# A change to a kernel

A Trainium2 kernel in Tile. Each change is traced through the code before it is run; then its result is given, and at the end why.

## The inputs

From the reference program:

~~~python
kernel_name = 'mk_seq_preln_d1_jaxref_r4_bfeaa9'
_drawn_inputs = setup_inputs
def setup_inputs(seed: int=0):
    np.random.seed(seed)
    _w = jnp.asarray
    def _L0_attn_setup():
        import jax, jax.numpy as jnp
        import numpy as np
        from jax import lax
        DIM = 256
        B, N = (4, 1024)
        def _rmsnorm(x, gamma):
            scale = jnp.asarray(x.shape[-1], x.dtype) ** 0.5
            norm = jnp.sqrt(jnp.sum(x * x, axis=-1, keepdims=True))
            return x / jnp.maximum(norm, 1e-12) * scale * gamma
        key = jax.random.key(seed)
        k1, k2 = jax.random.split(key)
        x = jax.random.normal(k1, (B, N, DIM), dtype=jnp.float32)
        w_qkva = jax.random.normal(k2, (3 * DIM, DIM), dtype=jnp.float32) * DIM ** (-0.5)
        gamma = jnp.ones((DIM,), dtype=jnp.float32)
        return {'x': x, 'w_qkva': w_qkva, 'gamma': gamma}
    _L0_attn_in = _L0_attn_setup()
    def _L0_ffn_setup():
        import jax, jax.numpy as jnp
        import numpy as np
        D_MODEL = 256
        HIDDEN = 1024
        NUM_ROUTED = 7
        TOP_K = 2
        def _swiglu(x_flat, wg, wu, wd):
            g = jnp.einsum('nd,edh->enh', x_flat, wg)
            u = jnp.einsum('nd,edh->enh', x_flat, wu)
            h = jax.nn.silu(g) * u
            return jnp.einsum('enh,ehd->end', h, wd)
        key = jax.random.key(seed)
        ks = jax.random.split(key, 8)
        s = 0.02
        return {'x': jax.random.normal(ks[0], (4, 512, D_MODEL), jnp.float32), 'router_w': jax.random.normal(ks[1], (NUM_ROUTED, D_MODEL), jnp.float32) * s, 'w_gate': jax.random.normal(ks[2], (NUM_ROUTED, D_MODEL, HIDDEN), jnp.float32) * s, 'w_up': jax.random.normal(ks[3], (NUM_ROUTED, D_MODEL, HIDDEN), jnp.float32) * s, 'w_down': jax.random.normal(ks[4], (NUM_ROUTED, HIDDEN, D_MODEL), jnp.float32) * s, 'sw_gate': jax.random.normal(ks[5], (1, D_MODEL, HIDDEN), jnp.float32) * s, 'sw_up': jax.random.normal(ks[6], (1, D_MODEL, HIDDEN), jnp.float32) * s, 'sw_down': jax.random.normal(ks[7], (1, HIDDEN, D_MODEL), jnp.float32) * s}
    _L0_ffn_in = _L0_ffn_setup()
    _d = {'L0_attn_x': _L0_attn_in['x'], 'L0_attn_w_qkva': _L0_attn_in['w_qkva'], 'L0_attn_gamma': _L0_attn_in['gamma'], 'L0_ffn_router_w': _L0_ffn_in['router_w'], 'L0_ffn_w_gate': _L0_ffn_in['w_gate'], 'L0_ffn_w_up': _L0_ffn_in['w_up'], 'L0_ffn_w_down': _L0_ffn_in['w_down'], 'L0_ffn_sw_gate': _L0_ffn_in['sw_gate'], 'L0_ffn_sw_up': _L0_ffn_in['sw_up'], 'L0_ffn_sw_down': _L0_ffn_in['sw_down']}
    _x0 = _d['L0_attn_x']
    _d['L0_attn_x'] = jax.random.normal(jax.random.fold_in(jax.random.key(seed), 1), (4, 1024, 256), dtype=_x0.dtype)
    del _x0
    return _d
def setup_inputs(seed=0):
    import zlib
    import numpy as np
    out = dict(_drawn_inputs(seed))
    spreads = {'L0_attn_gamma': (1.0, 0.2)}
    factors = {'L0_ffn_router_w': 4.691,
     'L0_ffn_w_gate': 3.991,
     'L0_ffn_w_up': 3.944,
     'L0_ffn_w_down': 3.948,
     'L0_ffn_sw_gate': 2.85,
     'L0_ffn_sw_up': 2.817,
     'L0_ffn_sw_down': 2.818}
    for name, (base, spread) in spreads.items():
        noise = np.random.default_rng([zlib.crc32(name.encode()), seed]).standard_normal(out[name].shape)
        drawn = base * np.exp(spread * noise) if base else spread * noise
        out[name] = jnp.asarray(drawn.astype(out[name].dtype))
    for name, factor in factors.items():
        out[name] = (out[name] * factor).astype(out[name].dtype)
    return out
~~~

## The kernel

This version passes the check below.

~~~python
from collections import deque
from contextlib import ExitStack
import concourse.bass as bass
import concourse.tile as tile
from concourse import mybir
from concourse.bass import ts
from concourse.masks import make_identity, make_upper_triangular
from concourse._compat import with_exitstack
FP = mybir.dt.float32
AF = mybir.ActivationFunctionType
ALU = mybir.AluOpType
AX = mybir.AxisListType
P = 128
LN_EPS = 1e-5
NORM2_MIN = 1e-24
@with_exitstack
def kernel_body(
    ctx: ExitStack,
    tc: tile.TileContext,
    x: bass.AP,
    w_qkva: bass.AP,
    gamma: bass.AP,
    router_w: bass.AP,
    w_gate: bass.AP,
    w_up: bass.AP,
    w_down: bass.AP,
    sw_gate: bass.AP,
    sw_up: bass.AP,
    sw_down: bass.AP,
    out: bass.AP,
):
    nc = tc.nc
    B, S, D = x.shape
    E, _, F = w_gate.shape
    ND = D // P
    NF = F // P
    NO = w_qkva.shape[0] // P
    TB = 512
    NT = TB // P
    BPB = S // TB
    NBLK = B * BPB
    NTILE = NBLK * NT
    EARLY = 5
    LAG = 4
    LA, NA = 512, 14
    LB, NB = 256, 5
    LC, NC = 128, 6
    NS = 1
    SLOTS = NA * LA + NB * LB + NC * LC
    NU = 2 * B * S // LC // 2
    places = [(b, j) for j in range(BPB) for b in range(B)]
    x_t = x.rearrange("b (j t p) d -> b j p t d", p=P, t=NT)
    out_t = out.rearrange("b (j t p) d -> b j p t d", p=P, t=NT)
    const = ctx.enter_context(tc.tile_pool(name="const", bufs=1))
    res = ctx.enter_context(tc.tile_pool(name="res", bufs=1))
    work = ctx.enter_context(tc.tile_pool(name="work", bufs=2))
    small = ctx.enter_context(tc.tile_pool(name="small", bufs=2))
    hp = ctx.enter_context(tc.tile_pool(name="hp", bufs=16))
    blk = ctx.enter_context(tc.tile_pool(name="blk", bufs=12))
    wp = ctx.enter_context(tc.tile_pool(name="wp", bufs=2))
    sp = ctx.enter_context(tc.tile_pool(name="sp", bufs=NF // 2))
    ps_mm = ctx.enter_context(tc.tile_pool(name="ps_mm", bufs=6, space=bass.MemoryType.PSUM))
    ps_o = ctx.enter_context(tc.tile_pool(name="ps_o", bufs=2, space=bass.MemoryType.PSUM))
    ordered = {mybir.EngineType.PE, mybir.EngineType.DVE, mybir.EngineType.Activation, mybir.EngineType.SP}
    ctx.enter_context(tc.manual_schedule(engines=ordered))
    xs = tc.dram_tile([SLOTS, D], FP, name="xs")
    ys = tc.dram_tile([SLOTS, D], FP, name="ys")
    FH = F // 2
    NP = NF // 2
    sums_of = tc.dram_tile([(E + 1) * NP, P, 4 * 2 * P], FP, name="sums_of")
    acc = [res.tile([P, NT, D], FP, tag=f"acc{s}", name=f"acc{s}") for s in range(NBLK)]
    xnT = [None] * NBLK
    full = [P, NTILE, E]
    oh = [res.tile(full, FP, tag=f"oh{k}", name=f"oh{k}") for k in range(2)]
    wt = [res.tile([P, NTILE], FP, tag=f"wt{k}", name=f"wt{k}") for k in range(2)]
    lg = res.tile(full, FP, tag="lg", name="lg")
    pre = res.tile(full, FP, tag="pre", name="pre")
    tot = res.tile([P, E, NTILE], FP, tag="tot", name="tot")
    mv2 = res.tile([P, NTILE, 2], FP, tag="mv2", name="mv2")
    roots = res.tile([P, NBLK + 2, 2 * NT], FP, tag="roots", name="roots")
    rstd = {}
    def load_x(s):
        b, j = places[s]
        nc.sync.dma_start(out=acc[s], in_=x_t[b, j])
    for t in range(NT):
        queue = nc.sync if t % 2 == 0 else nc.scalar
        queue.dma_start(out=acc[0][:, t, :], in_=x_t[0, 0][:, t, :])
    gam = const.tile([ND, P], FP, tag="gam", name="gam")
    nc.scalar.dma_start(out=gam, in_=gamma.rearrange("(c p) -> c p", p=P))
    wq = [blk.tile([P, NO // 2, D], FP, tag="blk", name=f"wq{k}") for k in range(2)]
    for k in range(2):
        nc.sync.dma_start(
            out=wq[k], in_=w_qkva.rearrange("(k o p) d -> k p o d", k=2, p=P)[k]
        )
    rw = work.tile([E, D], FP, tag="row", name="rw", bufs=8)
    nc.scalar.dma_start(out=rw, in_=router_w)
    for s in range(1, 4):
        load_x(s)
    def two_matrices(name, gate, up):
        t = wp.tile([P, 2, ND, F], FP, tag="wgu", name=f"wgu{name}")
        for k, w in enumerate((gate, up)):
            nc.sync.dma_start(out=t[:, k], in_=w.rearrange("(c p) f -> p c f", p=P))
        return t
    def third_matrix(name, down):
        t = wp.tile([P, NF, D], FP, tag="wd", name=f"wd{name}")
        nc.sync.dma_start(out=t, in_=down.rearrange("(c p) f -> p c f", p=P))
        return t
    shared = [two_matrices("_s", sw_gate[0], sw_up[0]), third_matrix("_s", sw_down[0])]
    for s in range(4, NBLK):
        load_x(s)
    ident = const.tile([P, P], FP, tag="ident", name="ident")
    make_identity(nc, ident)
    zero = const.tile([P, 1, D], FP, tag="zero", name="zero")
    nc.gpsimd.memset(zero, 0.0)
    zeros = nc.sync.dma_start(
        out=xs.rearrange("(p r) d -> p r d", p=P), in_=zero.to_broadcast([P, SLOTS // P, D])
    )
    nc.sync.dma_start(
        out=ys[SLOTS - (NC - NS) * LC :, :].rearrange("(p r) d -> p r d", p=P),
        in_=zero.to_broadcast([P, NC - NS, D]),
    )
    below = const.tile([P, P], FP, tag="below", name="below")
    make_upper_triangular(nc, below, val=1.0, diag=False)
    ones = const.tile([P, P], FP, tag="ones", name="ones")
    nc.gpsimd.memset(ones, 1.0)
    prio = const.tile([P, E], FP, tag="prio", name="prio")
    for e in range(E):
        nc.gpsimd.memset(prio[:, e : e + 1], float(E - e))
    step_i = const.tile([P, NU], mybir.dt.int32, tag="step_i", name="step_i")
    nc.gpsimd.iota(step_i, pattern=[[1, NU]], base=0, channel_multiplier=0)
    step = const.tile([P, NU], FP, tag="step", name="step")
    nc.gpsimd.tensor_copy(step, step_i)
    going = const.tile([P, E, NTILE], FP, tag="going", name="going")
    nc.gpsimd.memset(going, 1.0)
    nc.gpsimd.memset(going[:, :, 0:1], 0.0)
    def stats(s, mv, which):
        for t in range(NT):
            st = small.tile([P, 6], FP, tag="st", name=f"st{which}_{s}_{t}", bufs=4)
            nc.vector.bn_stats(st, acc[s][:, t, :])
            nc.vector.bn_aggr(mv[:, t, :], st)
    def normalized(s, t, mv, scale, which):
        xn = work.tile([P, D], FP, tag="row", name=f"xn{which}_{s}_{t}", bufs=8)
        nc.vector.tensor_scalar(
            xn, acc[s][:, t, :], mv[:, t, 0:1], scale[:, t : t + 1], ALU.subtract, ALU.mult
        )
        return xn
    def transposed(xn, s, which):
        dst = blk.tile([P, ND, TB], FP, tag="blk", name=f"T{which}_{s}")
        pts = [ps_mm.tile([P, TB], FP, tag="mm", name=f"pt{which}_{s}_{c}") for c in range(ND)]
        for t in range(NT):
            for c in range(ND):
                nc.tensor.transpose(pts[c][:, ts(t, P)], xn[t][:, ts(c, P)], ident)
        for c in range(ND):
            nc.scalar.copy(dst[:, c, :], pts[c])
        return dst
    xn1, hT, xn2, made, last = {}, {}, {}, {}, {}
    mv1 = {}
    def stats1(s):
        mv1[s] = small.tile([P, NT, 2], FP, tag="mv1", name=f"mv1_{s}", bufs=3)
        stats(s, mv1[s], 1)
    def norm(two, one):
        n = max(one - 2, 0) if one is not None else two
        root = roots[:, n if two is not None else NBLK + one]
        if two is not None:
            nc.vector.tensor_scalar_add(root[:, :NT], mv2[:, ts(two, NT), 1], LN_EPS)
        if one is not None:
            v = mv1[one][:, :, 1]
            nc.vector.tensor_scalar(root[:, NT:], v, LN_EPS, NORM2_MIN / D, ALU.add, ALU.mult)
            nc.vector.tensor_tensor(root[:, NT:], root[:, NT:], v, ALU.max)
        at = slice(0 if two is not None else NT, 2 * NT if one is not None else NT)
        nc.vector.reciprocal(root[:, at], root[:, at])
        nc.scalar.activation(root[:, at], root[:, at], AF.Sqrt)
        if two is not None:
            rstd[two] = root[:, :NT]
            mv = mv2[:, ts(two, NT), :]
            xn2[two] = [normalized(two, t, mv, rstd[two], 2) for t in range(NT)]
        if one is not None:
            xn1[one] = [normalized(one, t, mv1[one], root[:, NT:], 1) for t in range(NT)]
    def turn1(s):
        hT[s] = transposed(xn1.pop(s), s, 1)
    def qkva(s, c):
        b, j = places[s]
        ps = {}
        for k, part in ((2, "a"), (1, "kv"), (0, "q")):
            ps[part] = ps_mm.tile([P, TB], FP, tag="mm", name=f"{part}_{s}_{c}")
            for kc in range(ND):
                nc.tensor.matmul(
                    ps[part],
                    lhsT=wqT[:, kc, ts(k * ND + c, P)],
                    rhs=hT[s][:, kc, :],
                    start=(kc == 0),
                    stop=(kc == ND - 1),
                )
        a = hp.tile([P, TB], FP, tag="h", name=f"a_{s}_{c}")
        nc.scalar.activation(a, ps["a"], AF.Sigmoid)
        y = hp.tile([P, TB], FP, tag="h", name=f"y_{s}_{c}")
        nc.vector.tensor_tensor_scan(
            y, a, ps["kv"], 0.0 if j == 0 else last[b, c], ALU.mult, ALU.add
        )
        qy = hp.tile([P, TB], FP, tag="h", name=f"qy_{s}_{c}")
        nc.vector.tensor_mul(qy, ps["q"], y)
        if j + 1 < BPB:
            last[b, c] = const.tile([P, 1], FP, tag=f"last{b}_{c}", name=f"last{b}_{c}")
            nc.vector.tensor_copy(last[b, c], y[:, TB - 1 : TB])
        made[s, c] = qy
    def residual(s, c):
        qy = made.pop((s, c))
        pt = ps_o.tile([P, NT, P], FP, tag="o", name=f"pt_y{s}_{c}")
        for t in range(NT):
            nc.tensor.transpose(pt[:, t, :], qy[:, ts(t, P)], ident)
        nc.vector.tensor_add(acc[s][:, :, ts(c, P)], pt, acc[s][:, :, ts(c, P)])
    def stats2(s):
        stats(s, mv2[:, ts(s, NT), :], 2)
    def turn2(s):
        xnT[s] = transposed(xn2.pop(s), s, 2)
    def logits(s):
        pl = ps_o.tile([P, NT, E], FP, tag="o", name=f"pl_{s}")
        for t in range(NT):
            for c in range(ND):
                nc.tensor.matmul(
                    pl[:, t, :],
                    lhsT=xnT[s][:, c, ts(t, P)],
                    rhs=rwT[:, c, :],
                    start=(c == 0),
                    stop=(c == ND - 1),
                )
        nc.vector.tensor_copy(lg[:, ts(s, NT), :], pl)
    def weight_sums(e):
        w = shared[0] if e == E else two_matrices(f"_sum{e}", w_gate[e], w_up[e])
        kept = []
        for p in range(NP):
            t = sp.tile([P, 4, 2, P], FP, tag="s", name=f"s_sum{e}_{p}")
            lo, hi = ts(p, P), slice(FH + p * P, FH + (p + 1) * P)
            a11, a12 = w[:, :, 0, lo], w[:, :, 1, lo]
            a21, a22 = w[:, :, 0, hi], w[:, :, 1, hi]
            s1, s2, s3, s4 = (t[:, k] for k in range(4))
            nc.gpsimd.tensor_tensor(s1, a21, a22, ALU.add)
            nc.gpsimd.tensor_tensor(s3, a11, a21, ALU.subtract)
            nc.gpsimd.tensor_tensor(s2, s1, a11, ALU.subtract)
            nc.gpsimd.tensor_tensor(s4, a12, s2, ALU.subtract)
            nc.sync.dma_start(
                out=sums_of[e * NP + p], in_=t.rearrange("p k m f -> p (k m f)")
            )
            kept.append(t)
        return kept
    def route(g, first, n):
        at = slice(first, first + n)
        part = [P, n, E]
        prio_b = prio.unsqueeze(1).broadcast_to(part)
        def largest(logits, k):
            m = small.tile([P, n], FP, tag=f"m{k}", name=f"m{k}_{g}")
            nc.vector.tensor_reduce(m, logits, AX.X, ALU.max)
            hot = oh[k][:, at, :]
            nc.vector.tensor_tensor(hot, logits, m.unsqueeze(2).broadcast_to(part), ALU.is_equal)
            nc.vector.tensor_mul(hot, hot, prio_b)
            mp = small.tile([P, n], FP, tag=f"mp{k}", name=f"mp{k}_{g}")
            nc.vector.tensor_reduce(mp, hot, AX.X, ALU.max)
            nc.vector.tensor_tensor(hot, hot, mp.unsqueeze(2).broadcast_to(part), ALU.is_equal)
            return m, hot
        m1, oh1 = largest(lg[:, at, :], 0)
        rest = small.tile(part, FP, tag="rest", name=f"rest_{g}")
        nc.vector.scalar_tensor_tensor(rest, oh1, -3.0e38, lg[:, at, :], ALU.mult, ALU.add)
        yield
        m2, oh2 = largest(rest, 1)
        dm = small.tile([P, n], FP, tag="dm", name=f"dm_{g}")
        nc.vector.tensor_sub(dm, m1, m2)
        nc.scalar.activation(wt[0][:, at], dm, AF.Sigmoid)
        nc.scalar.activation(wt[1][:, at], dm, AF.Sigmoid, scale=-1.0)
        both = small.tile(part, FP, tag="both", name=f"both_{g}")
        nc.vector.tensor_add(both, oh1, oh2)
        yield
        yield
        for what, lhsT in (("pre", below), ("tot", ones)):
            ps = ps_o.tile(part, FP, tag="o", name=f"p{what}_{g}")
            nc.tensor.matmul(ps, lhsT=lhsT, rhs=both, start=True, stop=True)
            if what == "pre":
                nc.vector.tensor_copy(pre[:, at, :], ps)
            else:
                nc.vector.tensor_copy(tot[:, :, at].rearrange("p e t -> p t e"), ps)
    def row(name, shape=None):
        shape = shape or [P, E]
        if shape[0] == P and len(shape) == 3 and shape[1] * shape[2] > D // 4:
            return work.tile(shape, FP, tag="row", name=name, bufs=8)
        return small.tile(shape, FP, tag=name, name=name, bufs=1)
    def scan(name, src, keep, shape):
        flat = (lambda v: v.rearrange("p a b -> p (a b)")) if len(shape) == 3 else (lambda v: v)
        t = row(name, shape)
        nc.vector.tensor_tensor_scan(flat(t), flat(keep), flat(src), 0.0, ALU.mult, ALU.add)
        return t
    def over(name, n, size, first, k):
        bounds = row(f"{name}_b", [P, k])
        nc.vector.tensor_scalar(bounds, step[:, :k], float(size), float(first), ALU.mult, ALU.add)
        cmp = row(f"{name}_c", [P, E, k])
        nc.vector.tensor_tensor(
            cmp,
            n.unsqueeze(2).broadcast_to([P, E, k]),
            bounds.unsqueeze(1).broadcast_to([P, E, k]),
            ALU.is_gt,
        )
        r = row(name)
        nc.vector.tensor_reduce(r, cmp, AX.X, ALU.add)
        return r
    def owner(name, ends, k):
        cmp = row(f"{name}_c", [P, k, E])
        nc.vector.tensor_tensor(
            cmp,
            ends.unsqueeze(1).broadcast_to([P, k, E]),
            step[:, :k].unsqueeze(2).broadcast_to([P, k, E]),
            ALU.is_le,
        )
        r = row(name, [P, k])
        nc.vector.tensor_reduce(r, cmp, AX.X, ALU.add)
        nc.vector.tensor_scalar_min(r, r, float(E - 1))
        whole = small.tile([P, k], mybir.dt.int32, tag=f"{name}_i", name=f"{name}_i", bufs=1)
        nc.vector.tensor_copy(whole, r)
        return whole
    to, own = [], {}
    def places_of_tokens():
        upto = scan("upto", tot, going, [P, E, NTILE])
        count = row("count")
        nc.vector.tensor_copy(count, upto[:, :, NTILE - 1])
        c = over("c", count, LC, 0, NU)
        yield
        half_c = over("half_c", c, 2, 1, NU // 2)
        odd = row("odd")
        nc.vector.scalar_tensor_tensor(odd, half_c, -2.0, c, ALU.mult, ALU.add)
        nodd = row("nodd", [P, 1])
        nc.vector.tensor_reduce(nodd, odd, AX.X, ALU.add)
        nc.vector.tensor_scalar(nodd, nodd, E - 0.5, None, ALU.is_gt)
        nc.vector.tensor_add(c[:, E - 1 : E], c[:, E - 1 : E], nodd)
        yield
        def ends(name, v):
            e = scan(f"{name}_end", v, ones[:, :E], [P, E])
            s = row(f"{name}_start")
            nc.vector.tensor_sub(s, e, v)
            return s, e
        def granted(name, v, n, over=None):
            s, e = ends(f"{name}_want", v)
            if over is not None:
                nc.vector.tensor_scalar(s, s, over, None, ALU.add)
            g = row(name)
            nc.vector.tensor_scalar(g, s, -1.0, float(n), ALU.mult, ALU.add)
            nc.vector.tensor_scalar_max(g, g, 0.0)
            nc.vector.tensor_tensor(g, g, v, ALU.min)
            return g, e[:, E - 1 : E]
        fa = over("fa", c, 4, 3, NU // 4)
        three = row("three")
        nc.vector.scalar_tensor_tensor(three, fa, -4.0, c, ALU.mult, ALU.add)
        nc.vector.tensor_scalar(three, three, 2.5, None, ALU.is_gt)
        na, all_ = granted("na", fa, NA)
        more_, _ = granted("na3", three, NA, all_)
        nc.vector.tensor_add(na, na, more_)
        sa, ea = ends("na", na)
        left = row("left")
        nc.vector.scalar_tensor_tensor(left, na, -4.0, c, ALU.mult, ALU.add)
        nc.vector.tensor_scalar_max(left, left, 0.0)
        nb, _ = granted("nb", over("fb", left, 2, 1, NU // 2), NB)
        sb, eb = ends("nb", nb)
        yield
        last_ = row("last")
        nc.vector.scalar_tensor_tensor(last_, nb, -2.0, left, ALU.mult, ALU.add)
        sc, ec = ends("nc", last_)
        base = row("base")
        nc.vector.tensor_scalar_mul(base, sa, float(LA))
        bound = [row("bound0"), row("bound1")]
        nc.vector.tensor_scalar_mul(bound[0], na, float(LA))
        nc.vector.scalar_tensor_tensor(bound[1], nb, float(LB), bound[0], ALU.mult, ALU.add)
        shift = [row("shift0"), row("shift1")]
        at_b = row("at_b")
        nc.vector.tensor_scalar(at_b, sb, float(LB), float(NA * LA), ALU.mult, ALU.add)
        nc.vector.tensor_sub(at_b, at_b, bound[0])
        nc.vector.tensor_sub(shift[0], at_b, base)
        at_c = row("at_c")
        nc.vector.tensor_scalar(
            at_c, sc, float(LC), float(NA * LA + NB * LB), ALU.mult, ALU.add
        )
        nc.vector.tensor_sub(at_c, at_c, bound[1])
        nc.vector.tensor_sub(shift[1], at_c, at_b)
        yield
        def wide(v):
            return v.unsqueeze(1).broadcast_to(full)
        nc.vector.tensor_sub(upto, upto, tot)
        rank = row("rank", full)
        nc.vector.tensor_add(rank, pre, upto.rearrange("p e t -> p t e"))
        slot = row("slot", full)
        nc.vector.tensor_add(slot, rank, wide(base))
        for k in range(2):
            more = row("more", full)
            nc.vector.tensor_tensor(more, rank, wide(bound[k]), ALU.is_ge)
            nc.vector.tensor_mul(more, more, wide(shift[k]))
            nc.vector.tensor_add(slot, slot, more)
            if k == 0:
                yield
        for k in range(2):
            nc.vector.tensor_mul(oh[k], oh[k], slot)
            r = row(f"slot{k}", [P, NTILE])
            nc.vector.tensor_reduce(r, oh[k], AX.X, ALU.add)
            whole = res.tile([P, NTILE], mybir.dt.int32, tag=f"to{k}", name=f"to{k}")
            nc.vector.tensor_copy(whole, r)
            to.append(whole)
        yield
        own["a"] = owner("own_a", ea, NA)
        own["b"] = owner("own_b", eb, NB)
        own["c"] = owner("own_c", ec, NC)
        taken = small.tile([P, 1], mybir.dt.int32, tag="taken", name="taken", bufs=1)
        nc.vector.tensor_copy(taken, ec[:, E - 1 : E])
        own["taken"] = taken
    sent = []
    def behind(later, earlier):
        wait = mybir.DependencyInfo(mybir.DependencyClass.Sync, mybir.DependencyReason.DATA)
        tc.add_manual_dep(later.ins, earlier.ins.name, wait)
    def scatter(q):
        s, t = divmod(q, NT)
        xn = work.tile([P, D], FP, tag="row", name=f"xo_{q}", bufs=8)
        nc.vector.tensor_scalar(
            xn, acc[s][:, t, :], mv2[:, q, 0:1], rstd[s][:, t : t + 1], ALU.subtract, ALU.mult
        )
        for k in range(2):
            ins = nc.gpsimd.indirect_dma_start(
                out=xs,
                out_offset=bass.IndirectOffsetOnAxis(ap=to[k][:, q : q + 1], axis=0),
                in_=xn,
                in_offset=None,
            )
            tc.declare_no_dep(ins.ins, group="slots", reason="rows of different slots")
            tc.add_to_no_dep_group("slots", ins.ins)
            behind(ins, zeros)
            sent.append(ins)
        if t == NT - 1:
            scattered.add(s)
            sums_back(s)
    scattered, sums = set(), {}
    def sums_back(s):
        if s in scattered and s in sums:
            nc.vector.tensor_copy(acc[s], sums.pop(s))
    class Job:
        n = TB
        n_hidden, n_output = NF, NT
        turn_at = NF - 2
        out_after = range(NF)
        common = None
        def load_weights(self):
            pass
        def load_rows(self):
            pass
        def load_sums(self, p):
            pass
        def load_last(self):
            pass
        def turn(self):
            pass
        def end(self):
            pass
        def tile(self, pool, shape, tag, what):
            if self.common is None:
                return pool.tile(shape, FP, tag=tag, name=f"{what}{self.name}")
            if what not in self.common:
                self.common[what] = pool.tile(shape, FP, tag=tag, name=f"{what}_spare")
            return self.common[what]
        def hidden(self, f):
            n = self.n
            if f == 0:
                self.h = []
            ps = []
            for m, what in enumerate("gu"):
                ps.append(ps_mm.tile([P, TB], FP, tag="mm", name=f"{what}_{self.name}_{f}"))
                for c in range(ND):
                    nc.tensor.matmul(
                        ps[-1][:, :n],
                        lhsT=self.w[0][:, m, c, ts(f, P)],
                        rhs=self.x[:, c, :n],
                        start=(c == 0),
                        stop=(c == ND - 1),
                    )
            self.swiglu(*ps, f, n)
        def swiglu(self, pg, pu, f, n):
            sg = self.tile(hp, [P, TB], "h", f"sg{f}")
            nc.scalar.activation(sg[:, :n], pg[:, :n], AF.Silu)
            h = self.tile(hp, [P, TB], "h", f"h{f}")
            nc.vector.tensor_mul(h[:, :n], pu[:, :n], sg[:, :n])
            self.h.append(h)
        def output(self, t):
            po = ps_o.tile([P, D], FP, tag="o", name=f"o_{self.name}_{t}")
            for f in range(NF):
                nc.tensor.matmul(
                    po,
                    lhsT=self.h[f][:, ts(t, P)],
                    rhs=self.w[1][:, f, :],
                    start=(f == 0),
                    stop=(f == NF - 1),
                )
            self.take(po, t)
    class Shared(Job):
        def __init__(self, s):
            self.s, self.name, self.w = s, f"s{s}", shared
            if s == EARLY - 1:
                self.turn_at = self.n_hidden - 1
        x = property(lambda self: xnT[self.s])
        def swiglu(self, pg, pu, f, n):
            sg = hp.tile([P, TB], FP, tag="h", name=f"sg_{self.name}_{f}")
            nc.scalar.activation(sg, pg, AF.Sigmoid)
            nc.vector.tensor_mul(sg, pg, sg)
            h = hp.tile([P, TB], FP, tag="h", name=f"h_{self.name}_{f}")
            nc.vector.tensor_mul(h, pu, sg)
            self.h.append(h)
        def take(self, po, t):
            s = self.s
            if t == 0:
                self.sum = acc[s] if s in scattered else None
                if self.sum is None:
                    self.sum = blk.tile([P, NT, D], FP, tag="blk", name=f"sum{s}")
            nc.vector.tensor_add(self.sum[:, t, :], po, acc[s][:, t, :])
            if self.sum is not acc[s] and t == NT - 1:
                sums[s] = self.sum
                sums_back(s)
    class Big(Job):
        n_hidden, turn_at, out_after = 2 * NP, NP + 1, range(0, 2 * NP, 2)
        def token_sums(self):
            half = self.n // 2
            t = blk.tile([P, 4, TB // 2], FP, tag="blk", name=f"t_{self.name}")[:, :, :half]
            b11, b12 = self.x[:, 0, :half], self.x[:, 0, half : self.n]
            b21, b22 = self.x[:, 1, :half], self.x[:, 1, half : self.n]
            nc.vector.tensor_sub(t[:, 0], b12, b11)
            nc.vector.tensor_sub(t[:, 1], b22, t[:, 0])
            nc.vector.tensor_sub(t[:, 2], b22, b12)
            nc.vector.tensor_sub(t[:, 3], b21, t[:, 1])
            self.b = {"11": b11, "21": b21, "22": b22}
            self.b.update((f"t{k + 1}", t[:, k]) for k in range(4))
        def product(self, to, p, a, b, more=False):
            lo, hi = ts(p, P), slice(FH + p * P, FH + (p + 1) * P)
            for m in range(2):
                w = self.w[0][:, m]
                if a[0] == "s":
                    lhsT = self.sums_[p][:, int(a[1]) - 1, m]
                else:
                    lhsT = {"11": w[:, 0, lo], "12": w[:, 1, lo], "22": w[:, 1, hi]}[a]
                nc.tensor.matmul(
                    to[:, m, :],
                    lhsT=lhsT,
                    rhs=self.b[b],
                    start=not more and m == 0,
                    stop=True,
                    skip_group_check=True,
                )
        def bank(self, what, p):
            t = ps_mm.tile([P, 2, TB // 2], FP, tag="mm", name=f"{what}_{self.name}_{p}")
            return t[:, :, : self.n // 2]
        def row(self, what, p):
            t = hp.tile([P, 2, TB // 2], FP, tag="h", name=f"{what}_{self.name}_{p}")
            return t[:, :, : self.n // 2]
        def first(self, p):
            c11, s2t2 = self.bank("c11", p), self.bank("st", p)
            self.product(c11, p, "11", "11")
            self.product(s2t2, p, "s2", "t2")
            v = self.row("v", p)
            nc.scalar.copy(v, s2t2)
            nc.vector.tensor_add(v, c11, v)
            self.c11[p], self.v[p] = c11, v
        def hidden(self, k):
            p, second = divmod(k, 2)
            half, n = self.n // 2, self.n
            if k == 0:
                self.h, self.c11, self.v, self.part = [None] * NF, {}, {}, {}
                self.first(0)
            if not second:
                c12, c21 = self.bank("c12", p), self.bank("c21", p)
                self.product(c12, p, "s1", "t1")
                self.product(c21, p, "s3", "t3")
                lo, hi = (
                    blk.tile([P, 2, TB], FP, tag="blk", name=f"gu{r}_{self.name}_{p}")
                    for r in range(2)
                )
                w = self.row("w", p)
                nc.vector.tensor_add(w, c12, self.v[p])
                nc.vector.tensor_add(hi[:, :, half:n], c21, w)
                self.part[p] = c12, c21, lo, hi
                if p + 1 < NP:
                    self.first(p + 1)
                if p:
                    self.finish(p - 1)
            else:
                c12, c21, lo, hi = self.part[p]
                c11 = self.c11[p]
                self.product(c11, p, "12", "21", more=True)
                self.product(c12, p, "s4", "22", more=True)
                self.product(c21, p, "22", "t4", more=True)
                nc.scalar.copy(lo[:, :, :half], c11)
                nc.vector.tensor_add(lo[:, :, half:n], c12, self.v[p])
                nc.vector.tensor_add(hi[:, :, :half], c21, self.v[p])
                if p + 1 == NP:
                    self.finish(p)
        def finish(self, p):
            n = self.n
            for r, gu in enumerate(self.part.pop(p)[2:]):
                f = p + r * NP
                sg = hp.tile([P, TB], FP, tag="h", name=f"sg_{self.name}_{f}")
                self.silu(sg[:, :n], gu[:, 0, :n])
                h = hp.tile([P, TB], FP, tag="h", name=f"h_{self.name}_{f}")
                nc.vector.tensor_mul(h[:, :n], gu[:, 1, :n], sg[:, :n])
                self.h[f] = h
        def silu(self, to, g):
            nc.scalar.activation(to, g, AF.Silu)
        def sums_from(self, p, e):
            if p == 0:
                self.sums_ = []
            t = sp.tile([P, 4, 2, P], FP, tag="s", name=f"s_{self.name}_{p}")
            nc.sync.dma_start(out=t.rearrange("p k m f -> p (k m f)"), in_=e)
            self.sums_.append(t)
    class Late(Big):
        def __init__(self, s, before):
            self.s, self.name, self.before = s, f"s{s}", before
            if s == NBLK - 1:
                self.out_after = (2, 4, 6)
        x = property(lambda self: xnT[self.s])
        def load_weights(self):
            if self.before:
                self.w = self.before.w
            else:
                self.w = [two_matrices("_l", sw_gate[0], sw_up[0])]
        def load_sums(self, p):
            if self.before:
                self.sums_ = self.before.sums_
            else:
                self.sums_from(p, sums_of[E * NP + p])
        def load_last(self):
            if not self.before:
                self.w.append(third_matrix("_l", sw_down[0]))
        def turn(self):
            self.token_sums()
        def take(self, po, t):
            nc.vector.tensor_add(acc[self.s][:, t, :], po, acc[self.s][:, t, :])
            arrived(self.s, t)
    class Routed(Job):
        def __init__(self, name, kind, at, n, first):
            self.name, self.kind, self.at, self.n = f"_{name}", kind, at, n
            self.nt = self.n_output = n // P
            self.rows = slice(first, first + n)
            self.done = False
        def load_weights(self):
            own_ = own[self.kind]
            self.e = nc.sync.value_load(
                own_[0:1, self.at : self.at + 1], min_val=0, max_val=E - 1
            )
            w = self.tile(wp, [P, 2, ND, F], "wgu", "wgu")
            for m, matrix in enumerate((w_gate, w_up)):
                nc.sync.dma_start(
                    out=w[:, m],
                    in_=matrix[bass.ds(self.e, 1)].rearrange("e (c p) f -> p (e c) f", p=P),
                )
            self.w = [w]
        def load_rows(self):
            self.xr = self.tile(blk, [P, NT, D], "blk", "x")
            load = nc.sync.dma_start(
                out=self.xr[:, : self.nt, :],
                in_=xs[self.rows, :].rearrange("(p t) d -> p t d", t=self.nt),
            )
            if self is routed[0]:
                for ins in sent:
                    behind(load, ins)
        def load_last(self):
            wd = self.tile(wp, [P, NF, D], "wd", "wd")
            nc.sync.dma_start(
                out=wd, in_=w_down[bass.ds(self.e, 1)].rearrange("e (c p) f -> p (e c) f", p=P)
            )
            self.w.append(wd)
        def turn(self):
            self.x = self.tile(blk, [P, ND, TB], "blk", "xT")
            for c in range(ND):
                pt = ps_o.tile([P, TB], FP, tag="o", name=f"pt_x{self.name}_{c}")
                for t in range(self.nt):
                    nc.tensor.transpose(pt[:, ts(t, P)], self.xr[:, t, ts(c, P)], ident)
                nc.scalar.copy(self.x[:, c, : self.n], pt[:, : self.n])
        def take(self, po, t):
            if t == 0:
                self.y = self.tile(blk, [P, NT, D], "blk", "y")
            nc.scalar.copy(self.y[:, t, :], po)
        def end(self):
            nc.sync.dma_start(
                out=ys[self.rows, :].rearrange("(p t) d -> p t d", t=self.nt),
                in_=self.y[:, : self.nt, :],
            )
            self.done = True
    class Large(Routed, Big):
        def load_sums(self, p):
            at = sums_of[bass.ds(self.e * NP + p, 1)]
            self.sums_from(p, at.rearrange("e p r -> p (e r)"))
        def turn(self):
            super().turn()
            self.token_sums()
    class Small(Routed):
        n_hidden, turn_at = F // TB, F // TB - 1
        def __init__(self, *args):
            super().__init__(*args)
            self.n_output = 2
        def whole(self):
            self.load_rows()
            self.load_weights()
            self.load_last()
            self.turn()
            for f in range(self.n_hidden):
                self.hidden(f)
            for t in range(self.n_output):
                self.output(t)
            self.end()
        def hidden(self, f):
            if f == 0:
                self.h = []
            ps = []
            for m, what in enumerate("gu"):
                ps.append(ps_mm.tile([P, TB], FP, tag="mm", name=f"{what}_{self.name}_{f}"))
                for c in range(ND):
                    nc.tensor.matmul(
                        ps[-1],
                        lhsT=self.x[:, c, :P],
                        rhs=self.w[0][:, m, c, ts(f, TB)],
                        start=(c == 0),
                        stop=(c == ND - 1),
                    )
            self.swiglu(*ps, f, TB)
        def output(self, t):
            if t == 0:
                rows, self.h = self.h, []
                for k, h in enumerate(rows):
                    pt = ps_o.tile([P, TB], FP, tag="o", name=f"pt_h{self.name}_{k}")
                    for f in range(TB // P):
                        nc.tensor.transpose(pt[:, ts(f, P)], h[:, ts(f, P)], ident)
                    hT_ = self.tile(hp, [P, TB], "h", f"hT{k}")
                    nc.scalar.copy(hT_, pt)
                    self.h += [hT_[:, ts(f, P)] for f in range(TB // P)]
            else:
                super().output(0)
    def spare_blocks(jobs):
        taken = nc.values_load(own["taken"][0:1, 0:1], min_val=0, max_val=NC)
        with tc.If(taken > jobs[0].at, preferred_fallthrough_block=False):
            for job in jobs:
                job.whole()
    def pieces(jobs):
        before = None
        def load(job, after):
            after.load_rows()
            after.load_weights()
            if not isinstance(job, Big):
                for p in range(NP):
                    after.load_sums(p)
        for n, job in enumerate(jobs):
            after = jobs[n + 1] if n + 1 < len(jobs) else Job()
            if after is not routed[0] and job not in spare:
                load(job, after)
            left = before.n_output if before else 0
            for f in range(job.n_hidden):
                job.hidden(f)
                if f == job.turn_at:
                    after.turn()
                if isinstance(job, Big) and f % 2 and after is not routed[0]:
                    after.load_sums(f // 2)
                yield
                last_f = f + 1 == job.n_hidden
                while left and (last_f or f in job.out_after):
                    before.output(before.n_output - left)
                    left -= 1
                    if not left:
                        before.end()
                        if job in spare:
                            spare_blocks(spare[job])
                            load(job, after)
                        if after is not routed[0]:
                            after.load_last()
                    yield
                    if not last_f:
                        break
            if not before and after is not routed[0]:
                after.load_last()
            before = job
        for t in range(before.n_output):
            before.output(t)
            if t + 1 == before.n_output:
                before.end()
            yield
    def gather(q, k):
        yg = work.tile([P, D], FP, tag="row", name=f"yg{q}_{k}", bufs=8)
        nc.gpsimd.indirect_dma_start(
            out=yg,
            out_offset=None,
            in_=ys,
            in_offset=bass.IndirectOffsetOnAxis(ap=to[k][:, q : q + 1], axis=0),
        )
        return yg
    def add_rows(q):
        s, t = divmod(q, NT)
        for k in range(2):
            yg = gather(q, k)
            nc.vector.scalar_tensor_tensor(
                acc[s][:, t, :], yg, wt[k][:, q : q + 1], acc[s][:, t, :], ALU.mult, ALU.add
            )
    stats1(0)
    norm(None, 0)
    gamT = const.tile([P, ND], FP, tag="gamT", name="gamT")
    pt = ps_o.tile([P, TB], FP, tag="o", name="pt_gam")
    nc.tensor.transpose(pt[:, :ND], gam, ident[:ND, :ND])
    nc.scalar.copy(gamT, pt[:, :ND])
    wqT = const.tile([P, ND, NO * P], FP, tag="wqT", name="wqT")
    for o in range(0, NO, 3):
        for c in range(ND):
            pt = ps_mm.tile([P, TB], FP, tag="mm", name=f"pt_w{c}_{o}")
            for k in range(3):
                nc.tensor.transpose(pt[:, ts(k, P)], wq[o // 3][:, k, ts(c, P)], ident)
            nc.scalar.mul(wqT[:, c, o * P : (o + 3) * P], pt[:, : 3 * P], gamT[:, c : c + 1])
    turn1(0)
    rwT = const.tile([P, ND, E], FP, tag="rwT", name="rwT")
    for c in range(ND):
        pt = ps_o.tile([P, TB], FP, tag="o", name=f"pt_rw{c}")
        nc.tensor.transpose(pt[:, :E], rw[:, ts(c, P)], ident[:E, :E])
        nc.vector.tensor_copy(rwT[:, c, :], pt[:, :E])
    stats1(1)
    norm(None, 1)
    early = [Shared(s) for s in range(EARLY)]
    late = []
    for s in range(EARLY, NBLK):
        late.append(Late(s, late[-1] if late else None))
    a = [Large(f"a{k}", "a", k, LA, k * LA) for k in range(NA)]
    b = [Routed(f"b{k}", "b", k, LB, NA * LA + k * LB) for k in range(NB)]
    c = [Small(f"c{k}", "c", k, LC, NA * LA + NB * LB + k * LC) for k in range(NC)]
    tiles = {}
    c, rest = c[:NS], c[NS:]
    for job in rest:
        job.common = tiles
    spare = {b[0]: rest[:2], b[1]: rest[2:]}
    routed = [*c, b[0]]
    routed += [x for pair in zip(b[1:], a) for x in pair] + a[NB - 1 :]
    work_left = pieces(early + routed + late)
    def fill(n):
        for _ in range(n):
            next(work_left)
            next(routing, None)
    def drain():
        for _ in routing:
            next(work_left)
    groups = {4: (0, 4 * NT), 7: (4 * NT, 3 * NT), NBLK: (7 * NT, NT)}
    routing = iter(())
    for s in range(NBLK + 1):
        if s < NBLK:
            qkva(s, 0)
        else:
            fill(2)
        if s > 0:
            turn2(s - 1)
        if s < NBLK:
            qkva(s, 1)
        else:
            fill(1)
        if s > 0:
            logits(s - 1)
        if s in groups:
            drain()
            routing = route(s, *groups[s])
        if s < NBLK:
            residual(s, 0)
        if s + 1 < NBLK:
            turn1(s + 1)
        if s + 2 < NBLK:
            stats1(s + 2)
        if 1 < s < NBLK:
            fill(1)
        if s < NBLK:
            residual(s, 1)
            stats2(s)
            norm(s, s + 2 if s + 2 < NBLK else None)
        if 1 < s < NBLK:
            fill(1)
        if s < NBLK:
            kept = weight_sums(s)
    drain()
    routing = places_of_tokens()
    drain()
    routed[0].load_weights()
    routed[0].load_last()
    for q in range(NTILE):
        scatter(q)
        if q % 8:
            fill(1)
    routed[0].load_rows()
    due = {(s, t): 2 if s >= EARLY else 1 for s in range(NBLK) for t in range(NT)}
    def arrived(s, t):
        due[s, t] -= 1
        b, j = places[s]
        if s == NBLK - 1:
            if not due[s, t]:
                nc.sync.dma_start(out=out_t[b, j][:, t, :], in_=acc[s][:, t, :])
        elif not any(due[s, k] for k in range(NT)):
            nc.sync.dma_start(out=out_t[b, j], in_=acc[s])
    waiting = deque(range(NTILE))
    n = 0
    for _ in work_left:
        if not routed[-1].done:
            continue
        n += 1
        if n > LAG:
            for _ in range(2 if n % 8 == 0 else 1):
                if waiting:
                    q = waiting.popleft()
                    add_rows(q)
                    arrived(*divmod(q, NT))
    while waiting:
        q = waiting.popleft()
        add_rows(q)
        arrived(*divmod(q, NT))
_INS = [
    "L0_attn_x",
    "L0_attn_w_qkva",
    "L0_attn_gamma",
    "L0_ffn_router_w",
    "L0_ffn_w_gate",
    "L0_ffn_w_up",
    "L0_ffn_w_down",
    "L0_ffn_sw_gate",
    "L0_ffn_sw_up",
    "L0_ffn_sw_down",
]
_OUTS = [((4, 1024, 256), "float32")]
def kernel(**inputs):
    import numpy as _np
    import concourse.bacc as _bacc
    import concourse.tile as _tile
    from concourse import mybir as _mybir
    from concourse.bass_utils import run_bass_kernel_spmd as _run
    nc = _bacc.Bacc("TRN2", target_bir_lowering=False, num_devices=1)
    arrays, args = {}, []
    for name in _INS:
        a = _np.ascontiguousarray(inputs[name])
        arrays[f"in_{name}_dram"] = a
        args.append(nc.dram_tensor(f"in_{name}_dram", a.shape, _mybir.dt.from_np(a.dtype), kind="ExternalInput").ap())
    for i, (shape, dtype) in enumerate(_OUTS):
        dt = _mybir.dt.from_np(_np.dtype(dtype))
        args.append(nc.dram_tensor(f"out_{i}_dram", shape, dt, kind="ExternalOutput").ap())
    with _tile.TileContext(nc) as tc:
        kernel_body(tc, *args)
    r = _run(nc, [arrays], core_ids=[0])
    got = tuple(r.results[0][f"out_{i}_dram"] for i in range(len(_OUTS)))
    return got[0]
~~~

## The check

Each version is built for the chip and then run in the instruction-level simulator with its race detector on. The run must end, and the outputs must be finite and agree with the reference within bounds. A version can fail by a data race, a semaphore race, a deadlock, NaN or inf, wrong values, a read of memory that it has not written, or a refusal by the build. The simulator fills memory that was never written with NaN and refuses most reads of bytes that still belong to an earlier tile. Tile gives a tile its slot at its first write; tiles of one tag take their slots in the order in which the code first writes them, while other ready work may be reordered; a deadlock over slots is found when the kernel is built.

## Change 1, to the kernel above

~~~diff
--- before.py
+++ after.py
@@ -609,6 +609,8 @@
     class Late(Big):
         def __init__(self, s, before):
             self.s, self.name, self.before = s, f"s{s}", before
+            if not before:
+                self.out_after = range(4)
             if s == NBLK - 1:
                 self.out_after = (2, 4, 6)
         x = property(lambda self: xnT[self.s])
@@ -672,7 +674,7 @@
                 nc.scalar.copy(self.x[:, c, : self.n], pt[:, : self.n])
         def take(self, po, t):
             if t == 0:
-                self.y = self.tile(blk, [P, NT, D], "blk", "y")
+                self.y = self.tile(blk, [P, NT, D], "blk", "y") if self.common is None else self.xr
             nc.scalar.copy(self.y[:, t, :], po)
         def end(self):
             nc.sync.dma_start(
@@ -724,7 +726,8 @@
                     pt = ps_o.tile([P, TB], FP, tag="o", name=f"pt_h{self.name}_{k}")
                     for f in range(TB // P):
                         nc.tensor.transpose(pt[:, ts(f, P)], h[:, ts(f, P)], ident)
-                    hT_ = self.tile(hp, [P, TB], "h", f"hT{k}")
+                    what = f"hT{k}" if self.common is None else f"sg{k}"
+                    hT_ = self.tile(hp, [P, TB], "h", what)
                     nc.scalar.copy(hT_, pt)
                     self.h += [hT_[:, ts(f, P)] for f in range(TB // P)]
             else:
@@ -744,7 +747,7 @@
                     after.load_sums(p)
         for n, job in enumerate(jobs):
             after = jobs[n + 1] if n + 1 < len(jobs) else Job()
-            if after is not routed[0] and job not in spare:
+            if after is not routed[0]:
                 load(job, after)
             left = before.n_output if before else 0
             for f in range(job.n_hidden):
@@ -760,9 +763,9 @@
                     left -= 1
                     if not left:
                         before.end()
-                        if job in spare:
-                            spare_blocks(spare[job])
-                            load(job, after)
+                        if before is routed[-1]:
+                            for jobs_ in rest[:2], rest[2:]:
+                                spare_blocks(jobs_)
                         if after is not routed[0]:
                             after.load_last()
                     yield
@@ -824,9 +827,7 @@
     c, rest = c[:NS], c[NS:]
     for job in rest:
         job.common = tiles
-    spare = {b[0]: rest[:2], b[1]: rest[2:]}
-    routed = [*c, b[0]]
-    routed += [x for pair in zip(b[1:], a) for x in pair] + a[NB - 1 :]
+    routed = [x for pair in zip(c + b, a) for x in pair] + a[NS + NB :]
     work_left = pieces(early + routed + late)
     def fill(n):
         for _ in range(n):
~~~

### Trace

1. The hunks in order.
 - Hunk 1: `Late` with no predecessor (s=5) gets `out_after = range(4)`. It touches the issue points of `a13`'s four outputs.
 - Hunk 2: in jobs with `common`, `self.y` becomes `self.xr`. One spare tile of tag `blk` disappears.
 - Hunk 3: in those jobs `hT{k}` is looked up as `sg{k}`. Two spare tiles of tag `h` disappear.
 - Hunk 4: `load(job, after)` runs at the start of every job unless `after is routed[0]`.
 - Hunk 5: both `spare_blocks` run one after the other, just after `before.end()` when `before is routed[-1]`.
 - Hunk 6: `routed` becomes a zip of `c + b` with `a`, then `a[NS + NB :]`; `spare` is removed.

2. Does the new list lose or repeat a job? `c` is `[c0]` and `b` has 5, so the zip gives c0,a0,b0,a1,b1,a2,b2,a3,b3,a4,b4,a5. `a[6:]` adds a6 to a13, for 20 jobs in all (14 large, 5 medium, 1 small). `routed[0]` is c0 and `routed[-1]` is a13. The name `rest` in `pieces` is the one of `kernel_body`, bound before the generator first runs; the `rest` in `route` is local to it. No use of `spare` is left. Closed by the list itself.

3. Are the weights, rows and sums of a0 ready? In job c0, `after` is a0: `load_rows`, `load_weights`, then `if not isinstance(job, Big)` loads four sum tiles. `own["a"]` is written in `places_of_tokens`, drained before. `xs` reads: c0's `load_rows` has `behind(load, ins)` for all 64 scatters, and SP is an ordered engine. c0.load_rows must be issued before c0.turn, which the last early job calls at f=7. Job c0 starts only after that, so a0's load lies later on SP. The SP sequencer performs a DMA's wait before dispatch, as the Trainium skill's DMA page says, so a0's read cannot overtake the wait on the scatters.
 The `s` slots: 4 buffers, last held by `weight_sums` tiles whose store DMAs were issued before. The DRAM rows of `sums_of` are written in the main loop and read later, a dependence that Tile tracks.

4. Job c0 by hand. early[4] leaves 4 outputs. f=0: hidden, one output. f=1: hidden, `a0.turn()` including `token_sums`, then `last_f` sends the remaining three, and `after.load_last()` loads a0's `wd`. `blk` at the turn: xnT[5..7] 3, c0.x 1, a0.xr 1, a0.x 1, a0's t 1, making 7 of 12. `wgu`: shared and c0 hold two; a0 takes the shared slot once the early hidden matmuls and `weight_sums(7)` have read it. All those reads are issued earlier. `wd`: a0 takes the shared one after the last early output. No cycle.

5. Job a0, where c0 is now finished inside a Big job. c0.n_output is 2 and Big's out_after is 0,2,4,6, so c0.output(0) comes after f=0 and output(1) after f=2, followed by `end()` and b0's `load_last`. c0 has `common` None, so it allocates its own hT and y. `hp` holds 2 h tiles plus 2 hT, less than the 8 h tiles that a medium predecessor keeps. `ps_o` tiles are evacuated at once. Job a0 uses `sums_[0..3]`, all loaded in step 3.
 A middle trip: job b1, after=a2, not Big, so the four sums of a2 are loaded at the start; a1's sum reads ended with its hidden(7). Job a5, after=a6: `load_sums(f // 2)` after f=1,3,5,7, each after the last product that reads that p. Both agree.

6. `blk` in an a-to-a job at its fullest, at f=6: xnT 3, job.x and t 2, after.x and t 2, before.y 1, `hi` of p=3 and the gu tiles of p=2 3, making 11 of 12. The slots needed by p=3 do not wait for a later instruction, since the after.xr slot is freed by the transposes at f=5. The figure is within the pool size, and it is not raised by the new order.

7. The last trip: job late[0], before=a13. Range(4) gives output after f=0,1,2,3, and at f=3 left reaches 0: `end()`, then both spare blocks, then `late[1].load_last()`, which does nothing because `self.before` is set. late[0]'s own `wd` was requested in job a13 when a12 ended. The `wd` slots hold a13's (all reads issued) and `_l`. The spare `wd` takes a13's slot. `wgu`: a13's hidden reads are over, so the spare takes that slot beside `_l`. No later job asks for either tag, so holding them over two If blocks blocks nothing.

8. Do the If blocks find slots in the other pools? After hidden(3): part[1] is live with lo/hi (2), xnT 3, t 1, and y of a13 until its store ends. The spare adds x and xT, so 9 of 12. `hp`: v[2], h[0], h[4] and a few retiring rows, with a13's eight h tiles released by outputs issued earlier; the spare adds sg0, sg1, h0, h1. Before that, during f=0..3, a13's 8 h tiles coexist with v, w, sg and h of late[0]: 8 + v1,v2,w + sg + h0,h4 is about 14 of 16, and the earlier outputs only shorten it. Closed.

9. Is an open PSUM sum damaged by the spare matmuls? hidden(2) ran `first(2)`, so c11[2] waits for `more=True` at k=5 while the If runs. Its tile stays live, so the spare's `mm` tiles sit in other banks. The Trainium skill's PSUM page states that `first_mm` clears only the bank it writes × the quadrants. c12/c21 of p=1 were accumulated and evacuated at f=3, and c12/c21 of p=2 are not yet begun. ps_mm has 6 slots with one held. The bits persist whether the branch is taken or not. Closed.

10. Does `y = xr` destroy rows still needed? In `whole`: load_rows writes xr[:, :1], turn's transposes read it into xT, hidden reads only x, then take(po, 0) writes xr[:, 0, :] and end stores xr[:, :1]. The last transpose precedes the copy, and the PSUM product chain depends on it anyway. The next job's load into xr is a write after the store DMA's read of one tile, which Tile orders with a semaphore; each wait is for a full completion. No byte outside column 0 is read.

11. Does hT over sg lose data? hidden(0), hidden(1) write sg0, sg1 and h0, h1. output(0) transposes h0 into PSUM, copies into sg0, then h1 into sg1. The transposes read h tiles, not sg. sg's last reader is the DVE product giving h, which the transpose already needs. Keys `sg0`, `sg1` exist since n_hidden is 2. The following job's silu writes sg0 after the down matmuls have read it, again tracked on the tile. In the second If every tile is written by its own job before a read, so a skipped first If leaves nothing stale.

12. Can a gather precede a spare store to `ys`? `done` is set in a13.end(), but spare_blocks follow in the same generator step before any `yield`, and `n > LAG` postpones further. The gathers come later in the program and read all of `ys`, so Tile makes them wait. Rows of skipped blocks hold the zero fill, whose WAW with `end` is tracked. `taken > jobs[0].at` tests 1 and 3, matching rest[:2]=c1,c2 and rest[2:]=c3..c5. `own["taken"]` and `own["c"]` have tags of their own with one tile each, so they still hold their values.

13. Weighing. No fault was found. The riskiest new access is the spare matmuls executed while c11[2] is half summed, closed by the live `mm` tile and bank-wide clearing. Next is the reuse of xr and sg, closed by the reading order in `whole`. What remains uncertain is how the builder treats a live PSUM tile across an If. The forecast is that the version passes.

Verdict before the run: it passes the check (chance of passing: 88 in 100).

### Result

The version deadlocked.

~~~text
DeadlockException: Deadlock detected!
Tile g__c1_0_6630 (needed by I-6606, BassTileConditionalBlock from kernel.py::737) is waiting for a slot of tag 'mm' of pool 'ps_mm' (bufs=6); only 1 of that tag's slots is held (by c11_s5_2_6545), but this control-flow block can't start until as many are free as its body uses.
If the tiles on a line above must be live at the same time, raise bufs= for their tag or give some of them another tag.
  line 936, in kernel: with _tile.TileContext(nc) as tc:
~~~

## Trying a fix

The message says the If holding `g__c1_0` cannot start: of six `mm` slots only `c11_s5_2` holds one, yet five free are too few. Jobs c1 and c2 each make four `g`/`u` tiles, eight together, so the body likely claims all six. `range(4)` exhausts a13's outputs at f=3, where the call stands. There `hidden(2)` has run `first(2)`, and that tile's last matmul and readers come in `hidden(5)`, behind the block: a cycle. Moving `spare_blocks` into a `Big` job set it off. Step 9 saw the open tile but counted banks, not slots. With the bodies of these two blocks unchanged, the repair needs a point with no open `mm` tile; from f=0 to f=6 one always is. After `hidden(7)` none is, and before that `yield` the first gather is still unissued.

~~~diff
--- before.py
+++ after.py
@@ -757,4 +757,7 @@
                 if isinstance(job, Big) and f % 2 and after is not routed[0]:
                     after.load_sums(f // 2)
+                if before is routed[-1] and f + 1 == job.n_hidden:
+                    for jobs_ in rest[:2], rest[2:]:
+                        spare_blocks(jobs_)
                 yield
                 last_f = f + 1 == job.n_hidden
@@ -764,7 +767,4 @@
                     if not left:
                         before.end()
-                        if before is routed[-1]:
-                            for jobs_ in rest[:2], rest[2:]:
-                                spare_blocks(jobs_)
                         if after is not routed[0]:
                             after.load_last()
~~~

After `hidden(7)` every `mm` tile of s5 has its last reader issued, so all six slots can empty. In `hp` eight h tiles of s5 and four spare ones make 12 of 16; `blk` stays below 12. The gathers are the new risk: `end()` sets `done` at f=3, and `n` reaches 5, above `LAG`, only at the `yield` after the moved blocks. That margin is exact but fixed by program order. A pass is likely. Chance of passing: 86 in 100.

The patched version passed the check.

The run confirms that both `If` blocks can start behind `hidden(7)` and that the outputs agree; the patched version was not run on a chip. The remark above that step 9 counted banks, not slots, is too strong: the step gives the slot count and draws nothing from it. The patch cures the fault for the check. All of the change stays except the blocks' place directly behind a13's `end()`. The distance to the first gather shrinks to none spare. Another place, not tried, is before late[0]'s `hidden(0)`, if a13's outputs are all issued first.

## Why change 1 failed

The message gives the rule, here for a tag whose tiles in the body are all first written there: a control-flow block starts only when as many slots of the tag are free as its body uses, up to `bufs`. Slots that the body frees for itself later do not lower that number at the start. One slot of six was held and the start was refused, so the number here is six. Before the change the blocks stood inside `b[0]` and `b[1]`, whose `Job.hidden` reads its g and u tiles out in the same call, so no `mm` tile lived across them.

On a chip. The build stops while the instructions are being ordered, so no program exists and nothing reaches a chip.

The trace in hindsight. Step 9 went wrong. It had the held tile and the count, "ps_mm has 6 slots with one held", but asked only whether the spare matmuls could damage the open sum, and closed on bank separation. Step 8 opened with slots in "the other pools" and counted `blk` and `hp`, not what the body needs of `mm`. Step 7's "holding them over two If blocks blocks nothing" holds for `wgu` and `wd`, the two tags it speaks of.

The printed code held the evidence. `Small.hidden` takes its `mm` tiles straight from `ps_mm`, outside `common`, so they add up over the jobs of a block. A Tile `If` is scheduled as one unit with which no outside instruction interleaves, so a release that stands behind it cannot come in between. The old position, inside jobs with no open sum, was the contrast to draw. Step 13 left exactly this, a live PSUM tile across an If, as an uncertainty, and its forecast of a pass was wrong.

To carry over. When a Tile `If` block is moved, count for each tag the tiles that its body uses, up to `bufs`. Add every tile of that tag first written before the block and not used in it whose last use stands behind it and cannot be moved ahead of it. If the sum, with none of the added tiles used in the block, exceeds `bufs`, the block cannot start.
